# A change to a kernel

A Trainium2 kernel in Tile for eight cores. Each change is traced through the code before it is run; then its result is given, and at the end why.

## The inputs

From the reference program:

~~~python
kernel_name = 'mk_adj_resnorm_d4_adj_128_a78b43'
~~~

The reference program's inputs, by name, type and shape, before any split over the cores:

~~~text
x: bfloat16 [32, 512, 128]
adj: bfloat16 [512, 512]
L0_gnn_q: bfloat16 [128, 128]
L0_gnn_k: bfloat16 [128, 128]
L0_gnn_v: bfloat16 [128, 128]
L1_gnn_Wi: bfloat16 [128, 128]
L1_gnn_bi: bfloat16 [128]
L1_gnn_We: bfloat16 [256, 1]
L1_gnn_be: bfloat16 [1]
L1_gnn_Wn: bfloat16 [256, 128]
L1_gnn_bn: bfloat16 [128]
L1_gnn_Wm: bfloat16 [256, 128]
L1_gnn_bm: bfloat16 [128]
L2_gnn_weight: bfloat16 [3, 1, 128, 128]
L2_gnn_bias: bfloat16 [1, 1, 128]
L3_gnn_w3_w: bfloat16 [128, 256]
L3_gnn_w3_b: bfloat16 [128]
L3_gnn_u3_w: bfloat16 [128, 128]
L3_gnn_u3_b: bfloat16 [128]
L3_gnn_w4_w: bfloat16 [128, 256]
L3_gnn_w4_b: bfloat16 [128]
L3_gnn_w5_w: bfloat16 [128, 256]
L3_gnn_w5_b: bfloat16 [128]
L3_gnn_u5_w: bfloat16 [128, 128]
L3_gnn_u5_b: bfloat16 [128]
~~~

## The kernel

This version passes the check below.

~~~python
import math
from concourse import mybir
from concourse.libnrt import PhysicalAddress, get_dma_mask_from_physical, logical_to_physical_core_id
from concourse.masks import make_identity
ALU = mybir.AluOpType
ACT = mybir.ActivationFunctionType
F32 = mybir.dt.float32
F16 = mybir.dt.float16
BF16 = mybir.dt.bfloat16
NB = 4
P = 128
C = 4
N = 512
EPS = 1e-5
ORDER = "@@ORDER@@"
def input_shard_spec():
    return {"x": (("core_a", "core_b", "hbm"), None, None)}
def kernel(tc, ins, outs):
    nc = tc.nc
    out = outs[0]
    import contextlib
    with contextlib.ExitStack() as ctx:
        const = ctx.enter_context(tc.sbuf_pool(name="const", bufs=1))
        keep = ctx.enter_context(tc.sbuf_pool(name="keep", bufs=1))
        work = ctx.enter_context(tc.sbuf_pool(name="work", bufs=1))
        psum = ctx.enter_context(tc.psum_pool(name="psum", bufs=1))
        def psB(dtype=F32, b=3):
            return psum.tile([P, 512], dtype, name=f"psB{b}", tag=f"B{b}", bufs=2)
        idb = const.tile([P, P], BF16, name="idb")
        make_identity(nc, idb[:])
        idh = const.tile([P, P], F16, name="idh")
        nc.gpsimd.tensor_copy(idh[:], idb[:])
        ones = const.tile([P, P], F16, name="ones")
        nc.vector.memset(ones[:], 1.0)
        half = const.tile([P, P], F16, name="half")
        nc.vector.memset(half[:], 0.5)
        neghalf = const.tile([P, 4], F32, name="neghalf")
        nc.vector.memset(neghalf[:], -0.5)
        sel = const.tile([P, P], BF16, name="sel")
        nc.gpsimd.memset(sel[:], 0.0)
        nc.gpsimd.memset(sel[0:1], 1.0)
        def load(name, src, shape, eng):
            t = const.tile(shape, BF16, name=name)
            eng.dma_start(out=t[:], in_=src)
            return t
        def load_x(b, eng):
            t = keep.tile([P, C, P], BF16, name=f"xb{b}")
            eng.dma_start(out=t[:], in_=ins["x"][b].rearrange("(p c) d -> p c d", c=C))
            return t
        xb = [None] * NB
        q_s = load("q_s", ins["L0_gnn_q"][:, :], [P, P], nc.sync)
        k_s = load("k_s", ins["L0_gnn_k"][:, :], [P, P], nc.scalar)
        xb[0] = load_x(0, nc.sync)
        xb[1] = load_x(1, nc.scalar)
        v_s = load("v_s", ins["L0_gnn_v"][:, :], [P, P], nc.scalar)
        adjb = load("adjb", ins["adj"][:, :].rearrange("(p c) m -> p c m", c=C), [P, C, N], nc.sync)
        xb[2] = load_x(2, nc.sync)
        xb[3] = load_x(3, nc.sync)
        bias_b = const.tile([P, 8], BF16, name="bias_b")
        cols = ["L1_gnn_bi", "L1_gnn_bn", "L3_gnn_w3_b", "L3_gnn_u3_b", "L3_gnn_w4_b", "L3_gnn_w5_b", "L3_gnn_u5_b"]
        def load_col(i):
            nc.gpsimd.dma_start(out=bias_b[:, i : i + 1], in_=ins[cols[i]][:].unsqueeze(1))
        Wi = load("Wi", ins["L1_gnn_Wi"][:, :], [P, P], nc.sync)
        for i in range(7):
            load_col(i)
        nc.gpsimd.dma_start(out=bias_b[:, 7:8], in_=ins["L1_gnn_be"][:].partition_broadcast(P))
        We = load("We", ins["L1_gnn_We"][:, :].rearrange("(t p) o -> p (t o)", p=P), [P, 2], nc.sync)
        Wn = load("Wn", ins["L1_gnn_Wn"][:, :].rearrange("(t p) o -> p t o", p=P), [P, 2, P], nc.sync)
        Wm = load("Wm", ins["L1_gnn_Wm"][:, :].rearrange("(t p) o -> p t o", p=P), [P, 2, P], nc.sync)
        bm = const.tile([P, P], BF16, name="bm")
        nc.sync.dma_start(out=bm[:], in_=ins["L1_gnn_bm"][:].partition_broadcast(P))
        W2 = load("W2", ins["L2_gnn_weight"][:, :, :, :].rearrange("k a c d -> c (k a) d"), [P, 3, P], nc.sync)
        b2 = const.tile([P, P], BF16, name="b2")
        nc.sync.dma_start(
            out=b2[:], in_=ins["L2_gnn_bias"][:, :, :].rearrange("a b d -> (a b d)").partition_broadcast(P)
        )
        w3 = load("w3", ins["L3_gnn_w3_w"][:, :], [P, 256], nc.sync)
        w4 = load("w4", ins["L3_gnn_w4_w"][:, :], [P, 256], nc.sync)
        w5 = load("w5", ins["L3_gnn_w5_w"][:, :], [P, 256], nc.sync)
        u3 = load("u3", ins["L3_gnn_u3_w"][:, :], [P, P], nc.sync)
        u5 = load("u5", ins["L3_gnn_u5_w"][:, :], [P, P], nc.sync)
        def transpose_to(dst, src):
            ps = psB(BF16)
            nc.tensor.transpose(ps[:, 0:P], src, idb[:])
            yield
            nc.vector.tensor_copy(dst, ps[:, 0:P])
            yield
        qT = const.tile([P, P], BF16, name="qT")
        kT = const.tile([P, P], BF16, name="kT")
        M = const.tile([P, P], F16, name="M")
        adjT = const.tile([P, C, N], BF16, name="adjT")
        hm = const.tile([P, C, N], F16, name="hm")
        We_rep = const.tile([P, P], BF16, name="We_rep")
        bf = const.tile([P, 8], F32, name="bf")
        be = bf[:, 7:8]
        b1 = const.tile([P, 2], F32, name="b1")
        nb = const.tile([P, 2], F32, name="nb")
        bm1 = const.tile([P, P], F32, name="bm1")
        deg = const.tile([P, C], F32, name="deg")
        dv = const.tile([P, C], F32, name="dv")
        dg = const.tile([P, C, P], F16, name="dg")
        AhT = const.tile([P, C, N], F16, name="AhT")
        WA = const.tile([P, P], F16, name="WA")
        WB = const.tile([P, P], F16, name="WB")
        WC = const.tile([P, P], F16, name="WC")
        tw = const.tile([P, P], F32, name="tw")
        tw2 = const.tile([P, P], F32, name="tw2")
        nidb = const.tile([P, P], BF16, name="nidb")
        G3 = const.tile([P, 3, P], F16, name="G3")
        u3T = const.tile([P, P], BF16, name="u3T")
        u5T = const.tile([P, P], BF16, name="u5T")
        b_zr = const.tile([P, 4], F32, name="b_zr")
        def prep_adj(m):
            ps = psB(BF16)
            for c in range(C):
                nc.tensor.transpose(ps[:, c * P : (c + 1) * P], adjb[:, c, m::4], idb[:])
            yield
            nc.vector.tensor_copy(adjT[:, m, :], ps[:])
            yield
        def prep_rest():
            nc.gpsimd.tensor_copy(We_rep[:], We[:, 1:2].to_broadcast([P, P]))
            nc.gpsimd.tensor_copy(bf[:], bias_b[:])
            nc.gpsimd.tensor_scalar(b1[:], bf[:, 0:2], 1.0, None, ALU.add)
            nc.gpsimd.tensor_scalar(nb[:], bf[:, 0:2], -1.0, None, ALU.mult)
            nc.gpsimd.tensor_tensor(b_zr[:, 0:1], bf[:, 2:3], bf[:, 3:4], ALU.add)
            nc.gpsimd.tensor_tensor(b_zr[:, 1:2], bf[:, 4:5], bf[:, 3:4], ALU.add)
            nc.gpsimd.tensor_tensor(b_zr[:, 2:3], bf[:, 5:6], bf[:, 6:7], ALU.add)
            nc.gpsimd.tensor_scalar(nidb[:], idb[:], -1.0, None, ALU.mult)
            yield
            ps = psB()
            nc.tensor.matmul(ps[:, 0:P], lhsT=ones[:], rhs=Wm[:, 0], start=True, stop=True)
            yield
            nc.vector.tensor_sub(bm1[:], bm[:], ps[:, 0:P])
            yield
            for h in range(2):
                two = slice(2 * h, 2 * h + 2)
                nc.vector.tensor_scalar(hm[:, two], adjT[:, two], 0.0, 0.005, ALU.is_equal, ALU.mult)
                yield
                nc.vector.tensor_add(hm[:, two], hm[:, two], adjT[:, two])
                yield
            ps = psB()
            for c in range(C):
                for m in range(C):
                    nc.tensor.matmul(
                        ps[:, c : c + 1], lhsT=adjT[:, m, c * P : (c + 1) * P], rhs=ones[:, 0:1],
                        start=m == 0, stop=m == C - 1,
                    )
            yield
            nc.vector.tensor_copy(deg[:], ps[:, 0:C])
            yield
            nc.gpsimd.tensor_tensor(dv[:], deg[:], neghalf[:], ALU.pow)
            yield
            nc.gpsimd.tensor_scalar(WC[:], W2[:, 2], 2.0, None, ALU.mult)
            yield
            nc.gpsimd.tensor_scalar(tw2[:], W2[:, 2], -4.0, None, ALU.mult)
            nc.gpsimd.tensor_tensor(WB[:], tw2[:], W2[:, 1], ALU.subtract)
            yield
            nc.gpsimd.tensor_tensor(tw[:], W2[:, 0], W2[:, 1], ALU.add)
            nc.gpsimd.tensor_tensor(WA[:], tw[:], W2[:, 2], ALU.add)
            yield
            for c in range(C):
                nc.vector.tensor_scalar(dg[:, c], idh[:], dv[:, c : c + 1], None, ALU.mult)
            yield
            for m in range(C):
                ps = psB()
                for c in range(C):
                    nc.tensor.matmul(
                        ps[:, c * P : (c + 1) * P], lhsT=adjb[:, c, m::4], rhs=dg[:, c], start=True, stop=True
                    )
                yield
                if m % 2:
                    nc.scalar.activation(AhT[:, m], ps[:], ACT.Copy, scale=dv[:, m : m + 1])
                else:
                    nc.vector.tensor_scalar(AhT[:, m], ps[:], dv[:, m : m + 1], None, ALU.mult)
                yield
            for i, terms in enumerate((((w3, idb), (w4, nidb)), ((w4, idb),), ((w5, idb),))):
                ps = psB()
                parts = [(w[:, h * P : (h + 1) * P], ident) for w, ident in terms for h in range(2)]
                for j, (w, ident) in enumerate(parts):
                    nc.tensor.matmul(ps[:, 0:P], lhsT=w, rhs=ident[:], start=j == 0, stop=j == len(parts) - 1)
                yield
                nc.vector.tensor_copy(G3[:, i], ps[:, 0:P])
                yield
            yield from transpose_to(u3T[:], u3[:])
            yield from transpose_to(u5T[:], u5[:])
        def ck(t, c):
            return t[:, c * P : (c + 1) * P]
        def tok(ps):
            return ps[:].rearrange("p (c d) -> p c d", c=C)
        def copy_a(dst, src):
            nc.scalar.activation(dst, src, ACT.Copy)
        def layer_norm(b, s, dst, chunks=range(C)):
            first, n = chunks[0], len(chunks)
            st = work.tile([P, C, 3], F32, name=f"st{b}_{first}")
            for h in range(n // 2):
                two = slice(first + 2 * h, first + 2 * h + 2)
                nc.vector.bn_stats(
                    st[:, two].rearrange("p j k -> p (j k)"), s[:, two].rearrange("p j d -> p d j")
                )
                yield
            ve = work.tile([P, C], F32, name=f"ve{b}_{first}")
            rs = work.tile([P, C], F32, name=f"rs{b}_{first}")
            sl = slice(first, first + n)
            nc.gpsimd.tensor_scalar(ve[:, sl], st[:, sl, 2], 1.0 / P, EPS, ALU.mult, ALU.add)
            yield
            nc.gpsimd.tensor_tensor(rs[:, sl], ve[:, sl], neghalf[:, sl], ALU.pow)
            yield
            for c in chunks:
                eng = nc.gpsimd if c == C - 1 and n == C else nc.vector
                eng.tensor_scalar(dst[:, c], s[:, c], st[:, c, 1:2], rs[:, c : c + 1], ALU.subtract, ALU.mult)
                yield
        def to_feature(b, dst, src, ident=None, dt=F16):
            ps = psB(dt, b)
            for c in range(C):
                nc.tensor.transpose(ck(ps, c), src[:, c], (ident or idh)[:])
            yield
            nc.vector.tensor_copy(dst[:], ps[:])
            yield
        def elu_plus_1(b, dst, ps, neg_bias, bias_plus_1):
            u = work.tile([P, N], F16, name=f"elu_u{b}", tag=f"d{b}")
            nc.scalar.activation(u[:], ps[:], ACT.Relu, bias=neg_bias, scale=-1.0)
            yield
            e = work.tile([P, N], F16, name=f"elu_e{b}", tag=f"b{b}")
            nc.scalar.activation(e[:], u[:], ACT.Exp, scale=-1.0)
            yield
            nc.vector.scalar_tensor_tensor(dst[:], ps[:], bias_plus_1, e[:], ALU.add, ALU.max)
            yield
        fin = keep.tile([P, NB, C, P], BF16, name="fin")
        def batch(b):
            xT = work.tile([P, N], BF16, name=f"xT{b}", tag=f"a{b}")
            yield from to_feature(b, xT, xb[b], idb, BF16)
            if b == 0:
                yield from transpose_to(qT[:], q_s[:])
                yield from transpose_to(kT[:], k_s[:])
                ps = psB()
                nc.tensor.matmul(ps[:, 0:P], lhsT=qT[:], rhs=kT[:], start=True, stop=True)
                yield
                nc.vector.tensor_scalar(M[:], ps[:, 0:P], 1.0 / (8.0 * math.sqrt(128.0)), None, ALU.mult)
                yield
            YT = work.tile([P, N], F16, name=f"YT{b}", tag=f"b{b}")
            ps = psB(F32, b)
            nc.tensor.matmul(ps[:], lhsT=M[:], rhs=xT[:], start=True, stop=True)
            yield
            copy_a(YT[:], ps[:])
            yield
            th = work.tile([P, C, N], F16, name=f"th{b}", tag=f"T{b}")
            E = work.tile([P, C, N], F16, name=f"E{b}")
            for m in range(C):
                ps = psB(F32, b)
                nc.tensor.matmul(ps[:], lhsT=ck(xT, m), rhs=YT[:], start=True, stop=True)
                yield
                nc.scalar.activation(th[:, m], ps[:], ACT.Tanh)
                yield
                if b == 0:
                    yield from prep_adj(m)
                if m % 2:
                    two = slice(m - 1, m + 1)
                    nc.scalar.activation(E[:, two], th[:, two], ACT.Exp, scale=8.0)
                    yield
                    nc.vector.tensor_mul(E[:, two], E[:, two], adjT[:, two])
                    yield
            xv = work.tile([P, C, 129], F16, name=f"xv{b}", tag=f"p{b}")
            nc.gpsimd.memset(xv[:, :, 128:129], 1.0)
            ps = psB(F32, b)
            for c in range(C):
                nc.tensor.matmul(ck(ps, c), lhsT=ck(xT, c), rhs=v_s[:], start=True, stop=True)
            yield
            copy_a(xv[:, :, 0:P], tok(ps))
            yield
            rec = work.tile([P, C], F32, name=f"rec{b}")
            s = work.tile([P, C, P], F32, name=f"s{b}")
            for h in range(2):
                ps = psB(F32, b).rearrange("p (c f) -> p c f", c=2)
                for j in range(2):
                    for m in range(C):
                        nc.tensor.matmul(
                            ps[:, j, 0:129], lhsT=ck(E[:, m], 2 * h + j), rhs=xv[:, m], start=m == 0, stop=m == C - 1
                        )
                yield
                nc.vector.reciprocal(rec[:, 2 * h : 2 * h + 2], ps[:, :, 128])
                yield
                for j in range(2):
                    c = 2 * h + j
                    nc.vector.scalar_tensor_tensor(
                        s[:, c], ps[:, j, 0:P], rec[:, c : c + 1], xb[b][:, c], ALU.mult, ALU.add
                    )
                yield
            x1 = work.tile([P, C, P], F16, name=f"x1_{b}")
            yield from layer_norm(b, s, x1)
            x1T = work.tile([P, N], F16, name=f"x1T{b}", tag=f"a{b}")
            yield from to_feature(b, x1T, x1)
            x1b = work.tile([P, C, P], F32, name=f"x1b{b}")
            nc.gpsimd.tensor_tensor(x1b[:], x1[:], bm1[:].unsqueeze(1).to_broadcast([P, C, P]), ALU.add)
            yield
            xhT = work.tile([P, N], F16, name=f"xhT{b}", tag=f"c{b}")
            ps = psB(F32, b)
            nc.tensor.matmul(ps[:], lhsT=Wi[:], rhs=x1T[:], start=True, stop=True)
            yield
            yield from elu_plus_1(b, xhT, ps, nb[:, 0:1], b1[:, 0:1])
            nc.vector.tensor_scalar(xhT[:], xhT[:], -1.0, None, ALU.add)
            yield
            ps = psB(F32, b)
            for c in range(C):
                nc.tensor.matmul(ps[:, c : c + 1], lhsT=ck(xhT, c), rhs=We[:, 0:1], start=True, stop=True)
            pt = psB(F32, b)
            nc.tensor.matmul(pt[:], lhsT=We_rep[:], rhs=xhT[:], start=True, stop=True)
            yield
            asb = work.tile([P, C], F32, name=f"asb{b}")
            nc.vector.tensor_scalar(asb[:], ps[:, 0:C], be, 0.5, ALU.add, ALU.mult)
            yield
            P1 = work.tile([P, C, P], F16, name=f"P1{b}", tag=f"p{b}")
            ps = psB(F32, b)
            for c in range(C):
                nc.tensor.matmul(ck(ps, c), lhsT=ck(xhT, c), rhs=Wn[:, 0], start=True, stop=True)
            yield
            e = work.tile([P, C, N], F16, name=f"e{b}", tag=f"T{b}")
            nc.scalar.activation(e[:, 0], pt[:], ACT.Tanh, bias=asb[:, 0:1], scale=0.5)
            yield
            nc.scalar.activation(e[:, 1], pt[:], ACT.Tanh, bias=asb[:, 1:2], scale=0.5)
            yield
            nc.scalar.activation(P1[:], tok(ps), ACT.Copy, scale=0.5)
            yield
            nc.scalar.activation(e[:, 2], pt[:], ACT.Tanh, bias=asb[:, 2:3], scale=0.5)
            yield
            nc.scalar.activation(e[:, 3], pt[:], ACT.Tanh, bias=asb[:, 3:4], scale=0.5)
            yield
            pr = psB(F32, b)
            pa = psB(F32, b)
            for h in range(2):
                eh = e[:, 2 * h : 2 * h + 2]
                nc.vector.tensor_scalar(eh, eh, 1.0, None, ALU.add)
                yield
                nc.vector.tensor_mul(eh, eh, hm[:, 2 * h : 2 * h + 2])
                yield
                for m in (2 * h, 2 * h + 1):
                    nc.tensor.matmul(pr[:], lhsT=half[:], rhs=e[:, m], start=m == 0, stop=m == C - 1)
                for m in (2 * h, 2 * h + 1):
                    nc.tensor.matmul(pa[:], lhsT=P1[:, m], rhs=e[:, m], start=m == 0, stop=False)
                yield
            xs = work.tile([P, N], F16, name=f"xs{b}", tag=f"d{b}")
            nc.vector.tensor_mul(xs[:], pr[:], xhT[:])
            yield
            nc.tensor.matmul(pa[:], lhsT=Wn[:, 1], rhs=xs[:], start=False, stop=True)
            yield
            rT = work.tile([P, N], F16, name=f"rT{b}", tag=f"a{b}")
            yield from elu_plus_1(b, rT, pa, nb[:, 1:2], b1[:, 1:2])
            ps = psB(F32, b)
            for c in range(C):
                nc.tensor.matmul(ck(ps, c), lhsT=ck(xhT, c), rhs=Wm[:, 1], start=True, stop=False)
                nc.tensor.matmul(ck(ps, c), lhsT=ck(rT, c), rhs=Wm[:, 0], start=False, stop=True)
            yield
            s = work.tile([P, C, P], F32, name=f"s{b}")
            nc.vector.tensor_add(s[:], tok(ps), x1b[:])
            yield
            x2 = work.tile([P, C, P], F16, name=f"x2_{b}")
            yield from layer_norm(b, s, x2)
            x2T = work.tile([P, N], F16, name=f"x2T{b}", tag=f"c{b}")
            yield from to_feature(b, x2T, x2)
            U = work.tile([P, C, P], F16, name=f"U{b}", tag=f"b{b}")
            ps = psB(F32, b)
            for c in range(C):
                nc.tensor.matmul(ck(ps, c), lhsT=ck(x2T, c), rhs=WC[:], start=True, stop=True)
            yield
            copy_a(U[:], tok(ps))
            yield
            def propagate(ps, src, W, biased):
                for c in range(C):
                    if biased:
                        nc.tensor.matmul(ck(ps, c), lhsT=sel[:], rhs=b2[:], start=True, stop=False)
                    nc.tensor.matmul(
                        ck(ps, c), lhsT=ck(x2T, c), rhs=W[:], start=not biased, stop=False
                    )
                    for m in range(C):
                        nc.tensor.matmul(
                            ck(ps, c), lhsT=ck(AhT[:, m], c), rhs=src[:, m], start=False, stop=m == C - 1,
                        )
                    if c % 2:
                        yield
            V = work.tile([P, C, P], F16, name=f"V{b}", tag=f"d{b}")
            ps = psB(F32, b)
            yield from propagate(ps, U, WB, False)
            copy_a(V[:], tok(ps))
            yield
            s = work.tile([P, C, P], F32, name=f"s{b}")
            ps = psB(F32, b)
            yield from propagate(ps, V, WA, True)
            nc.vector.scalar_tensor_tensor(s[:], tok(ps), 0.0, x2[:], ALU.max, ALU.add)
            yield
            x3 = work.tile([P, C, P], F16, name=f"x3_{b}")
            yield from layer_norm(b, s, x3)
            hT = work.tile([P, N], F16, name=f"hT{b}")
            yield from to_feature(b, hT, x3)
            htok = x3
            for step in range(5):
                halves = [slice(0, 256), slice(256, 512)] if b == NB - 1 and step > 2 else [slice(0, N)]
                mT = work.tile([P, N], F16, name=f"mT{b}", tag=f"a{b}")
                r = work.tile([P, N], F16, name=f"r{b}", tag=f"c{b}")
                rh = work.tile([P, N], F16, name=f"rh{b}", tag=f"d{b}")
                z = work.tile([P, N], F16, name=f"z{b}", tag=f"b{b}")
                hv = work.tile([P, N], F16, name=f"hv{b}")
                if step < 4:
                    newtok = work.tile([P, C, P], F16, name=f"htok{b}")
                else:
                    s = work.tile([P, C, P], F32, name=f"s{b}")
                def half_step(k):
                    w = k.stop - k.start
                    ps = psB(F32, b)[:, 0:w]
                    for m in range(C):
                        nc.tensor.matmul(ps, lhsT=htok[:, m], rhs=adjT[:, m, k], start=m == 0, stop=m == C - 1)
                    yield
                    copy_a(mT[:, k], ps)
                    yield
                    pg = psB(F32, b)[:, 0:w]
                    nc.tensor.matmul(pg, lhsT=u3T[:], rhs=hT[:, k], start=True, stop=False)
                    nc.tensor.matmul(pg, lhsT=G3[:, 1], rhs=mT[:, k], start=False, stop=True)
                    yield
                    nc.scalar.activation(r[:, k], pg, ACT.Sigmoid, bias=b_zr[:, 1:2])
                    yield
                    ps = psB(F32, b)[:, 0:w]
                    nc.tensor.matmul(ps, lhsT=G3[:, 2], rhs=mT[:, k], start=True, stop=False)
                    nc.tensor.matmul(
                        pg, lhsT=G3[:, 0], rhs=mT[:, k], start=False, stop=True, skip_group_check=True
                    )
                    yield
                    nc.vector.tensor_mul(rh[:, k], r[:, k], hT[:, k])
                    yield
                    nc.tensor.matmul(ps, lhsT=u5T[:], rhs=rh[:, k], start=False, stop=True)
                    yield
                    nc.scalar.activation(z[:, k], pg, ACT.Sigmoid, bias=b_zr[:, 0:1])
                    yield
                    nc.scalar.activation(hv[:, k], ps, ACT.Tanh, bias=b_zr[:, 2:3])
                    yield
                    nc.vector.tensor_sub(hv[:, k], hv[:, k], hT[:, k])
                    yield
                    nc.vector.tensor_mul(hv[:, k], hv[:, k], z[:, k])
                    yield
                    nc.vector.tensor_add(hT[:, k], hT[:, k], hv[:, k])
                    yield
                    cs = range(k.start // P, k.stop // P)
                    sl = slice(cs[0], cs[-1] + 1)
                    ps = psB(F16, b)[:, 0:w]
                    for i, c in enumerate(cs):
                        nc.tensor.transpose(ck(ps, i), ck(hT, c), idh[:])
                    yield
                    p3 = ps.rearrange("p (c d) -> p c d", d=P)
                    if step < 4:
                        nc.vector.tensor_copy(newtok[:, sl], p3)
                        yield
                    else:
                        nc.vector.tensor_add(s[:, sl], p3, x3[:, sl])
                        yield
                        yield from layer_norm(b, s, fin[:, b], cs)
                parts = [half_step(k) for k in halves]
                while parts:
                    for part in list(parts):
                        try:
                            next(part)
                        except StopIteration:
                            parts.remove(part)
                            continue
                        yield
                if step < 4:
                    htok = newtok
        every = keep.tile([P, 8, NB, C * P], BF16, name="every")
        with tc.collective(replica_groups=[list(range(8))], shared_outs=[every[:]], sems=NB) as cc:
            def gather(b):
                outv = out[:, :, :].rearrange("(r b) (p c) d -> b p r (c d)", b=NB, c=C)[b]
                finv = fin[:, b].rearrange("p c d -> p (c d)")
                for arm in tc.SwitchCoreId([mybir.EngineType.Pool, mybir.EngineType.SP], n=256):
                    rank = arm.logical % 8
                    chip = arm.logical - rank
                    dst = logical_to_physical_core_id(chip, arm.node_id_4)
                    if rank:
                        pa = PhysicalAddress.from_phys(dst, node_id=arm.node_id_4)
                        cc.remote_dma(
                            every[:, rank, b], finv, remote_sem=cc.sems[b], pid=pa.pnc, routing_id=pa.rid,
                            dma_engine_mask=get_dma_mask_from_physical(int(arm) % 128, dst),
                        )
                    else:
                        nc.sync.dma_start(out=outv[:, 0], in_=finv)
                        if b == first_gather:
                            cc.wait_entry_barrier(synchronizes=[every[:]])
                        total = 0
                        for r in range(1, 8):
                            src = logical_to_physical_core_id(chip + r, arm.node_id_4)
                            total += get_dma_mask_from_physical(src, dst).bit_count()
                        cc.wait_inc(cc.sems[b], total, acquire=[every[:, 1:8, b]])
                        nc.sync.dma_start(out=outv[:, 1:8], in_=every[:, 1:8, b])
            streams = {str(b): batch(b) for b in range(NB)}
            streams["p"] = prep_rest()
            first_gather = 0
            seen = set()
            log = []
            def names():
                new = [x.name for x in nc.cur_bb.bb.instructions if x.name not in seen]
                seen.update(new)
                return new
            names()
            live = dict(streams)
            rnd = 0
            pos = {k: 0 for k in live}
            while live:
                for k in list(live):
                    if k == "p" and rnd < 36:
                        continue
                    if k != "p" and k != "0" and rnd < 12 * int(k):
                        continue
                    try:
                        next(live[k])
                        log.append((k, names()))
                    except StopIteration:
                        del live[k]
                        if k != "p":
                            gather(int(k))
                            names()
                rnd += 1
            import json
            print("GROUPS" + json.dumps(log) + "END")
~~~

## The check

Each version is built for the chip and then run in the instruction-level simulator with its race detector on. The run must end, and the outputs must be finite and agree with the reference within bounds. A version can fail by a data race, a semaphore race, a deadlock, NaN or inf, wrong values, a read of memory that it has not written, or a refusal by the build. The simulator fills memory that was never written with NaN and refuses most reads of bytes that still belong to an earlier tile. Tile gives a tile its slot at its first write; tiles of one tag take their slots in the order in which the code first writes them, while other ready work may be reordered; a deadlock over slots is found when the kernel is built.

## Change 1, to the kernel above

~~~diff
--- before.py
+++ after.py
@@ -12,7 +12,16 @@
 C = 4
 N = 512
 EPS = 1e-5
-ORDER = "@@ORDER@@"
+ORDER = (
+    "000001010000p112000020000000000000011ppp0pp10p00p00p02ppp11p11121001p0001011p0ppppp1ppp0pp2pp2p0p0p2"
+    "101p0001pp131312222222222200312212113223003221211111302333332332112300233122322313100320331321201012"
+    "0303212011210201102221011230201302331233322323132000123330300011111122222012012021000323111020111112"
+    "2223220211221031210223330333121330103232201123020222222120110200100310030233011333022110201021023300"
+    "2111001033331011121122200221030201301021233312010020001132311321200033300033311322212011221110113311"
+    "3101130000110323310010213110132221131220032111113323030230312030033312303111001331331032320211302113"
+    "3210320222001013222321111000210211320320233233230320002333303020000232333333333323232332333333332323"
+    "3233333333333333322223333333322333333333333333333"
+)
 def input_shard_spec():
     return {"x": (("core_a", "core_b", "hbm"), None, None)}
 def kernel(tc, ins, outs):
@@ -404,19 +413,20 @@
                     s = work.tile([P, C, P], F32, name=f"s{b}")
                 def half_step(k):
                     w = k.stop - k.start
-                    ps = psB(F32, b)[:, 0:w]
+                    bank = 0 if k.start else b
+                    ps = psB(F32, bank)[:, 0:w]
                     for m in range(C):
                         nc.tensor.matmul(ps, lhsT=htok[:, m], rhs=adjT[:, m, k], start=m == 0, stop=m == C - 1)
                     yield
                     copy_a(mT[:, k], ps)
                     yield
-                    pg = psB(F32, b)[:, 0:w]
+                    pg = psB(F32, bank)[:, 0:w]
                     nc.tensor.matmul(pg, lhsT=u3T[:], rhs=hT[:, k], start=True, stop=False)
                     nc.tensor.matmul(pg, lhsT=G3[:, 1], rhs=mT[:, k], start=False, stop=True)
                     yield
                     nc.scalar.activation(r[:, k], pg, ACT.Sigmoid, bias=b_zr[:, 1:2])
                     yield
-                    ps = psB(F32, b)[:, 0:w]
+                    ps = psB(F32, bank)[:, 0:w]
                     nc.tensor.matmul(ps, lhsT=G3[:, 2], rhs=mT[:, k], start=True, stop=False)
                     nc.tensor.matmul(
                         pg, lhsT=G3[:, 0], rhs=mT[:, k], start=False, stop=True, skip_group_check=True
@@ -438,7 +448,7 @@
                     yield
                     cs = range(k.start // P, k.stop // P)
                     sl = slice(cs[0], cs[-1] + 1)
-                    ps = psB(F16, b)[:, 0:w]
+                    ps = psB(F16, bank)[:, 0:w]
                     for i, c in enumerate(cs):
                         nc.tensor.transpose(ck(ps, i), ck(hT, c), idh[:])
                     yield
@@ -488,31 +498,11 @@
                         nc.sync.dma_start(out=outv[:, 1:8], in_=every[:, 1:8, b])
             streams = {str(b): batch(b) for b in range(NB)}
             streams["p"] = prep_rest()
-            first_gather = 0
-            seen = set()
-            log = []
-            def names():
-                new = [x.name for x in nc.cur_bb.bb.instructions if x.name not in seen]
-                seen.update(new)
-                return new
-            names()
-            live = dict(streams)
-            rnd = 0
-            pos = {k: 0 for k in live}
-            while live:
-                for k in list(live):
-                    if k == "p" and rnd < 36:
-                        continue
-                    if k != "p" and k != "0" and rnd < 12 * int(k):
-                        continue
+            first_gather = min(range(NB), key=lambda b: ORDER.rindex(str(b)))
+            with tc.manual_schedule(engines={mybir.EngineType.PE, mybir.EngineType.Activation, mybir.EngineType.DVE, mybir.EngineType.Pool}):
+                for k in ORDER:
                     try:
-                        next(live[k])
-                        log.append((k, names()))
+                        next(streams[k])
                     except StopIteration:
-                        del live[k]
                         if k != "p":
                             gather(int(k))
-                            names()
-                rnd += 1
-            import json
-            print("GROUPS" + json.dumps(log) + "END")
~~~

### Trace

1. The diff, hunk by hunk.
- `ORDER` becomes a string over `0 1 2 3 p`.
- `half_step` gains `bank = 0 if k.start else b`. Its `ps`, `pg`, second `ps` and F16 transpose tile use tag `B{bank}` (2 slots per tag, 8 banks over B0..B3).
- The round-robin loop and its log are removed. `first_gather` is computed from `ORDER`, and the streams advance under `tc.manual_schedule` for PE, Activation, DVE and Pool. `gather` is now called inside that block.

2. Question: does each stream get exactly as many `next` calls as it has yields plus one? Too few would skip a `gather`; too many would raise StopIteration twice and gather twice.
- Batch 0: 103 yields before the steps (2 for xT, 6 for qT, kT and M, 2 for YT, 20 in the m loop, 73 from xv through hT). Four steps of 14 give 56, and the last step gives 14+8=22. That is 181, so 182 calls.
- Batches 1 and 2 lack the six q/k/M yields and eight `prep_adj` yields: 167, so 168 calls.
- Batch 3: 89 + 3·14 = 131, then step 3 split gives 28, and step 4 split gives 2·(14+5)=38. That is 197, so 198 calls.
- `p`: 32 yields, 33 calls.
- The sum is 749; the string has seven lines of 100 and one of 49. Running counts by line for 0: 45, 61, 86, 112, 137, 161, 182. For 1: 18, 43, 73, 94, 127, 158, 168. For 2: 7, 39, 66, 97, 118, 134, 161, 168. For 3: 0, 24, 42, 64, 85, 114, 156, 198. For p: 30, 33. All match, so each last character is the one that reaches StopIteration.

3. Question: does any stream read a shared constant before its writer is traced? The string opens `00000 1 0 1 0000 p 11`.
- Batch 0's calls 7 and 8 write `M`. Batch 1's third call, the first user of `M` outside batch 0, comes after call 10 of batch 0. Batch 2's third call is later still.
- Next come `2`, `0000` (calls 11–14), `2`, then fourteen zeros (15–28). Call 28 copies `adjT[:, 3]`. Only then come `11ppp0pp`; p4 and p6 read `adjT` for `hm`, and batch 1's first `E` multiply is its call 10, later again.
- `bm1` is written by p3; `x1b` is batch 0's call 49, in line 2.
- `hm` is complete at p7, and `e` times `hm` is batch 0's call 64, in line 3.
- `AhT`, `G3`, `u3T` and `u5T` are complete by p32, early in line 2, where batch 0 stands at call 49. In batch 0 their first readers are calls 88 and 105 or later, in the other batches call 74 or later.
- `b1`, `nb`, `We_rep`, `bf` and `b_zr` are written at p1. Every read follows its write.

4. Tag B3 is shared by batch 0's `psB()`, all of `p`, and batch 3. Batch 0 finishes its B3 use at call 28, before p2 opens the first `p` tile there. Each `p` tile is read in the next `p` call. Batch 3's first character follows p33. At most one tile is live until then.

5. Question: can the fixed in-order queues deadlock on a PSUM slot? Inside one batch the crowded places are calls 55–74. Call 55 opens `ps` and `pt`; 56 finishes `ps`; 57 opens the new `ps` in its slot. Calls 60 and 62 finish `ps` and `pt` before call 65 opens `pr` and `pa`. Call 69 finishes `pr`, so call 74 has a slot while `pa` is finished at 73.
In an unsplit step, the first `ps` is read at segment 2, `pg` is open from 3 to 8, the second `ps` from 5 to 9, and the transpose from 13 to 14. At most two are live.

6. The split halves advance alternately: A1, B1, A2, B2 and so on. On one tag, A3 and B3 would hold both slots when A5 wants a third, while A's `pg` is freed only at A8. With a fixed order that would stop for ever. `bank = 0 if k.start else b` sends the second half (start 256) to B0 and leaves the first on B3, so each tag sees at most two live tiles.

7. Does batch 0 still hold B0 then? After the last `0` there are 25 characters `3` in line 7 and 42 in line 8, 67 in all. Batch 3 has therefore made 131 calls, and its next call, number 132, is the first of split step 3. Batch 0 has ended, with its last B0 tile read at `nc.vector.tensor_add(s[:, sl], p3, x3[:, sl])`. No slot cycle arises.

8. SBUF tags with one buffer are per batch, so interleaving batches cannot mix them. In order: `xT`, `x1T`, `rT`, `mT` on a; `YT`, elu `e`, `U`, `z` on b; `xhT`, `x2T`, `r` on c; `u`, `xs`, `V`, `rh` on d. Each older tile has its last reader in an earlier call: `xT` is last used by the xv matmuls before `x1T`, and `x2T` in the second `propagate` before `r`.
`htok` has one slot: the new tile is first written at segment 14, after both halves read the old one at A1 and B1. The `while parts` loop finishes both halves before `htok = newtok`.

9. Accumulation into `pg`: the u3T matmul with `start=True`, G3[:,1], a sigmoid read, then G3[:,0] with `start=False`. The Trainium skill's PSUM page says a matmul without first_mm adds where the bit is set and that a synchronised mid-group read is allowed. The only `start=True` of the same half step between them goes to `ps`, in the other slot, which is a different bank, so the bits of `pg` survive. The halves sit in B3 and B0, also separate banks.

10. Gather: last positions are ordered 1 (line 7, `0211320320`), then 0, then 2, then 3 in line 8. `first_gather` is 1, and `gather(1)` is the first one traced, so `cc.wait_entry_barrier` precedes every `wait_inc` on rank 0. Each batch has its own `cc.sems[b]`, and `total` is recomputed from the masks. Peers send without waiting on rank 0's results, so a wait there closes no cycle. Reads of `fin[:, b]` are disjoint from later writes to other batches. How `manual_schedule` treats a core switch on Pool is not shown, so nothing rests on it.

11. The removed loop contained only logging and `next` calls, no waits.

12. Weighing: counts, constant order, slots and accumulation all close. The riskiest new access is the second half's PSUM tiles on B0, closed by batch 0 having ended 67 characters of `3` earlier and by two tiles at most per tag. The residual doubt is the unseen behaviour of the scheduling block around the gather. The forecast is a pass.

Verdict before the run: it passes the check (chance of passing: 88 in 100).

### Result

The version passed the check.

## Why change 1 passed

A near version deadlocked:

~~~text
concourse.bass_interp.DeadlockException: Deadlock detected!
Tile psB3_1100 (needed by I-1101, InstMatmult from kernel.py::315) is waiting for a slot of tag 'B3' of pool 'psum' (bufs=2); all of that tag's slots are held by psB3_1095, psB3_464.
If the tiles on a line above must be live at the same time, raise bufs= for their tag or give some of them another tag.
Core 0, ins I-1102, InstMatmult from kernel.py::378 deadlocked waiting for instruction I-1101, InstMatmult from kernel.py::315 to start in instruction I-1102
Core 0, ins I-1103, InstMatmult from kernel.py::379 deadlocked waiting for instruction I-1102, InstMatmult from kernel.py::378 to start in instruction I-1103
[cut]
~~~

From that version to this one (the hunks that bear on the fault; 4 others are left out):

~~~diff
--- before.py
+++ after.py
@@ -14,12 +14,12 @@
 EPS = 1e-5
 ORDER = (
-    "0000001p1000012012000000000000p000101pp0p0p0020pp1100p01p1p111p10201pp00011ppp1ppp202p02321ppppp1ppp"
-    "pp32101010000122222033112220311020332020222300212221132011011322100002221312302121110221012013202111"
-    "1212220212213312212121220313213112313133311133332232111111121300033113330011131011210120210110211103"
-    "3303032022202220002121002020122130110331011303111113123103330000000013001130332110001132112020021211"
-    "33312003032203233332321023333303103331320132321231122002023002002102012310221031011201210212pp202011"
-    "1222111220232111101202331033231320232112201021102022112101112321010320330320221111120000003333332332"
-    "2002032300332003303332303303332332300220033033223001123030323300333233302333300323322323333333333332"
-    "2333333333333333323322322332233333333333333333333"
+    "000001010000p112000020000000000000011ppp0pp10p00p00p02ppp11p11121001p0001011p0ppppp1ppp0pp2pp2p0p0p2"
+    "101p0001pp131312222222222200312212113223003221211111302333332332112300233122322313100320331321201012"
+    "0303212011210201102221011230201302331233322323132000123330300011111122222012012021000323111020111112"
+    "2223220211221031210223330333121330103232201123020222222120110200100310030233011333022110201021023300"
+    "2111001033331011121122200221030201301021233312010020001132311321200033300033311322212011221110113311"
+    "3101130000110323310010213110132221131220032111113323030230312030033312303111001331331032320211302113"
+    "3210320222001013222321111000210211320320233233230320002333303020000232333333333323232332333333332323"
+    "3233333333333333322223333333322333333333333333333"
 )
 def input_shard_spec():
~~~

The place most likely to break is the fixed order over tag B3, which has 2 slots. `psB()` defaults to `b=3`, so batch 0's setup, all of `prep_rest` and batch 3 draw on it. Batch 3 needs both slots in its call 41, which opens `ps` and `pt` together.

The passing `ORDER` has 30 `p` in its first string, and the second opens `101p0001pp`. The 31st `p` call transposes `u5` into a B3 tile, the 32nd copies it out, and batch 3's first character comes after the 33rd.

The near `ORDER` has 29 `p` in its first string and two at the start of the second; the last two stand in the fifth, in `pp202011`. The `u5` tile therefore stays held meanwhile. Batch 3's 41st `3` falls in the fourth string. The message fits: I-1101 is the `pt` matmul, and by the call counts the only B3 tiles open then are the `ps` just before it and the `u5` tile, so psB3_1095 and psB3_464 are these two. In-order PE then cannot pass I-1101. The release is the DVE copy of the 32nd `p` call, and in the forced order it stands behind DVE work that needs later matmuls, such as batch 3's `xs`, which reads `pr`.

The message and the code (`bufs=2`, `manual_schedule`) decide this rule. The split halves' `bank` guards a later place that the near version never reached; not run.

On a chip. No chip run of this version is shown, and a pass in the simulator leaves that open.

The trace in hindsight. Step 4 decided it: "Batch 3's first character follows p33", with each `p` tile read in the next `p` call. Step 5 supplies the pair `ps`/`pt` (batch 0's call 55, batch 3's call 41).

No step that decides the verdict is false, but two sentences are. Step 11 says that the removed loop held "only logging and `next` calls, no waits"; it also called `gather`, which holds rank 0's waits, and the new loop keeps that call. Step 12 says that batch 0 ended "67 characters of `3` earlier"; 67 is the number of `3`s after the last `0`, and the first of them is already call 132, so batch 0 ends just before the split, as step 7 has it. Step 3's "105 or later" is loose: in batch 0, `u3T` and `G3` are first read in call 106. The recounts 182, 168, 168, 198 and 33 sum to 749, and 25 + 42 = 67.

Step 12 names the B0 tiles of the split halves as the riskiest access; the near run stopped earlier, at batch 3's `pt`, because a tile of `prep_rest` held a slot. Steps 6 and 7 therefore have no run against them. Step 10 left `manual_schedule` around the core switch open, as its code is not printed; the pass settles that for the simulator only.

To carry over. When a fixed issue order interleaves generators that share a PSUM tag, count for every tile the calls between its first write and its last reader, and check that no more tiles are live at once, over all streams, than the tag has slots.
